# A change to a kernel

A Trainium2 kernel in raw Bass. Each change is traced through the code before it is run; then its result is given, and at the end why.

## The inputs

From the reference program:

~~~python
kernel_name = 'mk_early_fusion_d1_tok_img1024_r4_497c3c'
~~~

The reference program's inputs, by name, type and shape:

~~~text
x: float32 [64, 3, 224, 224]
txt: float32 [64, 32, 256]
L0_tok_W1: float32 [768, 256]
L0_tok_b1: float32 [256]
L0_tok_W2: float32 [256, 256]
L0_tok_b2: float32 [256]
L0_attn_ln1_w: float32 [256]
L0_attn_Wq: float32 [256, 256]
L0_attn_Wk: float32 [256, 256]
L0_attn_Wv: float32 [256, 256]
L0_attn_rel_bias: float32 [32, 16]
L0_attn_scale: float32 [16]
L0_attn_Wo: float32 [256, 256]
L0_attn_ln2_w: float32 [256]
L0_attn_W1: float32 [256, 1024]
L0_attn_W2: float32 [1024, 256]
L0_ffn_Wr: float32 [256, 8]
L0_ffn_W1: float32 [8, 256, 1024]
L0_ffn_b1: float32 [8, 1024]
L0_ffn_W2: float32 [8, 1024, 256]
L0_ffn_b2: float32 [8, 256]
~~~

## The kernel

This version passes the check below. Parts that the changes do not touch are left out, as marked.

~~~python
import concourse.bass as bass
from concourse import mybir
from contextlib import ExitStack
import numpy as np
def relative_bucket_runs(distances, buckets, max_distance):
    exact = buckets // 2
    n = np.arange(1, distances, dtype=np.int32)
    large = exact + (np.log(n.astype(np.float32) / np.float32(exact))
                     / np.float32(np.log(max_distance / exact)) * np.float32(buckets - exact)).astype(np.int32)
    bucket = np.where(n < exact, n, np.minimum(large, buckets - 1))
    runs = []
    for d, k in zip(n.tolist(), bucket.tolist()):
# ... lines 13 to 17 left out
class Chain:
    def __init__(self, eng, sem, wait_apart):
        self.wait_apart = wait_apart
        self.eng, self.sem, self.base, self.n, self.loops = eng, sem, 0, 0, []
    def step(self, ins, apart=False):
        ins.then_inc(self.sem, 1)
        self.n += 1
        value = self.base + self.n
        if apart and not isinstance(value, int):
            value = self.eng.snap(self.eng.to_reg(value))
            self.wait_apart()
        self.eng.wait_ge(self.sem, value)
    def enter(self, trip, steps):
        self.loops.append((self.base, self.n, steps))
        self.base, self.n = trip * steps + (self.base + self.n), 0
    def leave(self, trips):
        base, n, steps = self.loops.pop()
        assert self.n == steps, (self.n, steps)
        self.base, self.n = base, n + trips * steps
def early_fusion_kernel(nc, x, txt, tok_W1, tok_b1, tok_W2, tok_b2, ln1_w, Wq, Wk, Wv, rel_bias, scale, Wo,
                        ln2_w, W1, W2, Wr, fW1, fb1, fW2, fb2, out):
    F32, BF16, F16, I32, U32 = mybir.dt.float32, mybir.dt.bfloat16, mybir.dt.float16, mybir.dt.int32, mybir.dt.uint32
    ALU, ACT, AX = mybir.AluOpType, mybir.ActivationFunctionType, mybir.AxisListType
    B, C, IMG, _ = x.shape
    TXT, D = txt.shape[1], txt.shape[2]
    PS = 16
    GP = IMG // PS
    NP_ = GP * GP
    S = NP_ + TXT
    T = S // 2
# ... lines 48 to 51 left out
    W = NT * T
    NTILES = N // T
    H = scale.shape[0]
    HD = D // H
    HV = HD + 1
    HP = 64
    NBUCK = rel_bias.shape[0]
    KC = D // 128
    HID = W1.shape[1]
    MC = HID // 128
    NE = Wr.shape[1]
    CAP = max(4, -(-2 * N // NE))
    GROUPS = CAP // W
    SLOTC = CAP // T
    R = 128 // NE
    GT = NTILES // R
# ... lines 68 to 81 left out
    with ctx:
        def sb(name, shape, dt=F32, stack=ctx):
            return stack.enter_context(nc.sbuf_tensor(name, shape, dt))
        def sem(name):
            return ctx.enter_context(nc.semaphore(name))
        logits = sb("logits", [T, NTILES, NE])
        ident = sb("ident", [128, 128])
        group_ones = sb("group_ones", [128, 128])
        earlier_ones = sb("earlier_ones", [128, 128])
        diff = sb("diff", [128, 128], I32)
        difff = sb("difff", [128, 128])
        neg_half = sb("neg_half", [T, 128])
        ln_eps = sb("ln_eps", [T, 128])
        rms_eps = sb("rms_eps", [T, 128])
        tok_p = sb("tok_p", [T, 1])
        tok_pi = sb("tok_pi", [T, 1], I32)
        diff_low = sb("diff_low", [128, 128], I32)
# ... lines 99 to 104 stand in the diff
            return sb(name, shape, dt, p1)
        w1t = s1("w1t", [2 * KROW, HALF, D])
        w2t = s1("w2t", [128, KC, D])
        b1t = s1("b1t", [128, KC])
        b2t = s1("b2t", [T, D])
        wqkv = s1("wqkv", [128, KC, 3 * D])
        wo = s1("wo", [128, KC, D])
        w1m = s1("w1m", [128, KC, HID])
        w2m = s1("w2m", [128, MC, D])
# ... lines 114 to 159 left out
        def s2(name, shape, dt=F32):
            return sb(name, shape, dt)
# ... lines 162 to 175 left out
        need = s2("need", [128, 2])
        posi = s2("posi", [T, NTILES, NE], I32)
        posh = s2("posh", [T, NTILES, NE], I32)
        slot_a = s2("slot_a", [T, NE + 1, NTILES], BF16)
        slot_b = s2("slot_b", [T, NE + 1, NTILES], BF16)
        oh_b = [s2(f"oh_b{k}", [T, LT, T], BF16) for k in range(2)]
        oh_a = [s2(f"oh_a{k}", [T, LT, 2, SLOTC], BF16) for k in range(2)]
        eq_a = [s2(f"eq_a{k}", [T, LT, SLOTC], BF16) for k in range(2)]
        zero_w = s2("zero_w", [T, T], BF16)
        idx_t = s2("idx_t", [T, 32])
        idx_all = s2("idx_all", [T, (NE + 1) * 32], U32)
        idx_cur = [s2(f"idx_cur{k}", [T, NT], U32) for k in range(2)]
        we1 = [s2(f"we1_{k}", [128, KC, HID]) for k in range(2)]
# ... lines 189 to 196 stand in the diff
            return ctx.enter_context(nc.psum_tensor(name, shape, F32))
        G = [pb(f"G{k}", [128, 512]) for k in range(2)]
        SC = [pb(f"SC{k}", [128, 2, 512]) for k in range(2)]
        Y = [pb(f"Y{k}", [128, 512]) for k in range(2)]
        tok_in, qkv_in, weights_in, consts_in = sem("tok_in"), sem("qkv_in"), sem("weights_in"), sem("consts_in")
        pool_consts = sem("pool_consts")
        zrow_ready, rows_out, toeplitz_in = sem("zrow_ready"), sem("rows_out"), sem("toeplitz_in")
        table_diff, table_exp, setup_done = sem("table_diff"), sem("table_exp"), sem("setup_done")
        img_in = [sem(f"img_in{b}") for b in range(2)]
        text_in = sem("text_in")
        filled = [sem(f"filled{k}") for k in range(2)]
        evacuated = [sem(f"evacuated{k}") for k in range(2)]
        ln1_stats, ln1_scales, xs_done = sem("ln1_stats"), sem("ln1_scales"), sem("xs_done")
        qk_scaled, qk_high, qk_copied, qk_normed = sem("qk_scaled"), sem("qk_high"), sem("qk_copied"), sem("qk_normed")
        scores_done, exp_done, probs_done, pv_done, y_normed = (
            sem("scores_done"), sem("exp_done"), sem("probs_done"), sem("pv_done"), sem("y_normed"))
        h0_kept, xa_done = sem("h0_kept"), sem("xa_done")
        hy_done, y2_sums, r2_done = sem("hy_done"), sem("y2_sums"), sem("r2_done")
        ln2_stats, ln2_scales, xn2_done = sem("ln2_stats"), sem("ln2_scales"), sem("xn2_done")
        h1_stored, xn2_stored = sem("h1_stored"), sem("xn2_stored")
        dve_step, pool_step = sem("dve_step"), sem("pool_step")
        exps_done, score_ready, score_stored = sem("exps_done"), sem("score_ready"), sem("score_stored")
        shifted = sem("shifted")
        scoreT_filled, counts_ready, counts_summed = sem("scoreT_filled"), sem("counts_ready"), sem("counts_summed")
        offs_ready, offs_summed, pos_ready, posT_filled, pos_copied = (
            sem("offs_ready"), sem("offs_summed"), sem("pos_ready"), sem("posT_filled"), sem("pos_copied"))
        phase2_init = sem("phase2_init")
        onehot_ready, onehot_used, list_filled, list_done = (
            sem("onehot_ready"), sem("onehot_used"), sem("list_filled"), sem("list_done"))
        idx_ready = sem("idx_ready")
        gathered = [sem(f"gathered{k}") for k in range(2)]
        scattered = [sem(f"scattered{k}") for k in range(2)]
        expert_in = [sem(f"expert_in{k}") for k in range(2)]
        fb2_in = sem("fb2_in")
# ... lines 231 to 236 stand in the diff
            "qkv": ([("qk", 0), ("qk", 2), ("v", 0)], [("qk", 1), ("qk", 3), ("v", 1)]),
            "qkT": [("qkT", c) for c in range(H // 2)],
            "after": ([("yT", 1), ("wo", 0), ("y2T", 0)], [("yT", 0), ("wo", 1), ("y2T", 1)]),
            "router": [("x2T", 0), ("x2T", 1), ("rtT", 0), ("rt", 0)],
        }
        EARLY = 3
        w1_blocks = lambda k, lo, hi: [("w1", m) for m in range(lo, hi) if m % 2 == k]
        body = (
            [("tok2", 0)] + BANKED["after"][0] + w1_blocks(0, 0, EARLY) + BANKED["front"][0] + BANKED["qkv"][0]
            + w1_blocks(0, EARLY, MC) + [("w2", 0), ("w2", 1)] + BANKED["router"],
            [("yT", 0), ("tok2", 1)] + BANKED["after"][1][1:] + w1_blocks(1, 0, EARLY) + BANKED["front"][1]
            + w1_blocks(1, EARLY, EARLY + 1) + BANKED["qkv"][1] + w1_blocks(1, EARLY + 1, MC) + BANKED["qkT"],
# ... lines 249 to 257 left out
        class Part:
# ... lines 259 to 267 left out
            def bank(self, *key):
# ... lines 269 to 272 left out
            def wait_filled(self, eng, *key):
                eng.wait_ge(filled[self.bank(*key)], self.count(*key))
            def wait_evacuated(self, eng, *key):
                eng.wait_ge(evacuated[self.bank(*key)], self.count(*key))
            def wait_free(self, eng, *key):
                k = self.bank(*key)
                n = self.order[k].index(key)
                if self.kind != "first" or n >= 1:
                    eng.wait_ge(evacuated[k], self.base[k] + n)
# ... lines 282 to 285 left out
        def pe_block(part, key, ins):
            ins.then_inc(filled[part.bank(*key)], 1)
# ... lines 288 to 305 left out
        def pe_tok2(part, j, b):
# ... lines 307 to 314 left out
            for half in range(2):
                n = T if half == 0 else LASTP
                at = b * NP_ + half * T
# ... lines 318 to 355 left out
        def pe_scores(part, j, g, first):
# ... lines 357 to 361 left out
            for hh in range(2):
                lo = HP * hh
                rows = slice(lo, lo + HP)
# ... lines 365 to 399 left out
        def pe_w2(part, pieces):
            for n in pieces:
                b, t = n // 8, n // 4
                if n == 0:
                    for m in range(MC - 2, MC):
                        part.wait_evacuated(pe, "w1", m)
                if n % 8 == 0:
                    part.wait_free(pe, "w2", b)
                at = (t % 2) * D
# ... lines 409 to 418 left out
        for m, steps in ((0, {11: 2, 12: 1, 13: 2, 14: 2, 15: 1, 16: 3, 17: 1, 18: 2, 19: 1, 24: 1}),
                         (1, {26: 3, 27: 3, 28: 3, 29: 3, 30: 2, 31: 2})):
            at = 0
# ... lines 422 to 438 left out
        def pe_attention(part, j):
            first = part.kind == "first"
            w2 = (lambda lo: None) if first else (lambda lo: pe_w2(part, range(lo, lo + 2)))
# ... lines 442 to 489 left out
        def pe_rt(part):
            copied = part.count("rtT", 0)
            if not isinstance(copied, int):
                copied = pe.snap(pe.to_reg(copied))
                wait_apart(pe)
            pe.wait_ge(evacuated[part.bank("rtT", 0)], copied)
            for t in range(NT):
                last = pe.transpose(part.g("rt", 0)[0:T, t * NE:(t + 1) * NE], logitsT[:, t * T:(t + 1) * T],
                                    ident[0:NE, 0:NE])
            pe_block(part, ("rt", 0), last)
        G2 = [G[0], G[1], SC[0][:, 0, :], SC[0][:, 1, :]]
        BLK = {**{("w1", m): m for m in range(MC)}, ("w2", 0): MC, ("xT", 0): MC + 1, ("xT", 1): MC + 2,
# ... lines 502 to 507 stand in the diff
            return n * (NBLK // 4) + ((2 + BLK[key]) // 4 + 1)
        def wait_evacuated2(eng, n, key):
            eng.wait_ge(evacuated2[bank2(key)], count2(n, key) + 1)
        def wait_free2(eng, n, key):
            eng.wait_ge(evacuated2[bank2(key)], n * (NBLK // 4) + ((2 + BLK[key]) // 4 + 1))
        def wait_apart(eng):
            eng.wait_ge(pool_consts, 6)
        block = ctx.enter_context(nc.Block())
        @block.sync
        def _(sp):
            for half in range(2):
                for c in range(C):
                    src = tok_W1[c * PS * PS:(c + 1) * PS * PS, :].rearrange("(y x) d -> y x d", x=PS)
                    lo = half * KROW + c * PS
                    sp.dma_start(w1t[lo:lo + PS, :, :], src[:, half * HALF:(half + 1) * HALF, :]).then_inc(tok_in, 16)
            def load_images(j):
                for b in range(2):
                    for half in range(2):
                        for c in range(C):
                            lo = half * KROW + c * PS
                            src = x[2 * j + b] if isinstance(j, int) else x[bass.ds(2 * j + b, 1)].rearrange("o c y x -> (o c) y x")
                            src = src[c].rearrange("(g r) x -> r g x", r=PS)
                            n = IMG - half * HALF
                            dst = img[b][lo:lo + PS, :].rearrange("p (g x) -> p g x", x=IMG)
                            sp.dma_start(dst[:, :, 0:n], src[:, :, half * HALF:]).then_inc(img_in[b], 16)
            def load_text(j):
                if not (isinstance(j, int) and j == 0):
                    sp.wait_ge(h0_kept, j)
                    sp.wait_ge(xa_done, j)
                src = txt[2 * j:2 * j + 2] if isinstance(j, int) else txt[bass.ds(2 * j, 2)]
                sp.dma_start(h0[LASTP:T, 1:NT:2, :], src.rearrange("b s d -> s b d")).then_inc(text_in, 16)
            def store_h1(part, j):
                part.wait_evacuated(sp, "w2", 1)
                dst = out_rows[bass.ds(j * W, W)] if not isinstance(j, int) else out_rows[j * W:(j + 1) * W]
                sp.dma_start(dst.rearrange("(t p) d -> p t d", p=T), hy[:, :, :]).then_inc(h1_stored, 16)
            def store_xn2(j):
                sp.wait_ge(xn2_done, j + 2)
                dst = xd[bass.ds(j * W, W), 0:D] if not isinstance(j, int) else xd[j * W:(j + 1) * W, 0:D]
                sp.dma_start(dst.rearrange("(t p) d -> p t d", p=T), xn2[:, :, :]).then_inc(xn2_stored, 16)
            load_images(0)
            sp.dma_start(w2t[:, :, :], tok_W2.rearrange("(c p) n -> p c n", p=128)).then_inc(tok_in, 16)
            sp.dma_start(b2t[:, :], tok_b2.partition_broadcast(T)).then_inc(tok_in, 16)
            load_text(0)
            for k, src in enumerate((Wq, Wk, Wv)):
                sp.dma_start(wqkv[:, :, k * D:(k + 1) * D], src.rearrange("(c p) n -> p c n", p=128)).then_inc(qkv_in, 16)
            sp.wait_ge(zrow_ready, 1)
            pitch = 2 * S - 1 + T
            sp.dma_start(bass.AP(zrow_d, 0, [[T * pitch, H], [pitch + 1, T], [1, 2 * S - 1]]),
                         zrow[:, :].unsqueeze(1).to_broadcast([H, T, 2 * S - 1])).then_inc(rows_out, 16)
            sp.dma_start(mrow_d[:, :], mrow[:, :]).then_inc(rows_out, 16)
            sp.wait_ge(rows_out, 32)
            toep = lambda h, n: bass.AP(zrow_d, h * T * pitch + S - 1, [[pitch, T], [T * pitch, H // 2], [1, n]])
            mx = lambda h, o, n: bass.AP(mrow_d, h * S + o, [[0, T], [S, H // 2], [1, n]])
            for k in range(2):
                h = k * (H // 2)
                m = mtmp[k][:, 0:H // 2 * QW].rearrange("p (h q) -> p h q", q=QW)
                sp.dma_start(bias_t[:, h:h + H // 2, 0:S], toep(h, S)).then_inc(toeplitz_in, 16)
                sp.dma_start(bias_t[:, h:h + H // 2, S:QW], toep(h, T)).then_inc(toeplitz_in, 16)
                sp.dma_start(m[:, :, 0:S], mx(h, 0, S)).then_inc(toeplitz_in, 16)
                sp.dma_start(m[:, :, S:QW], mx(h, T, T)).then_inc(toeplitz_in, 16)
            for dst, src in ((wo, Wo), (w1m, W1), (w2m, W2), (wr, Wr)):
                sp.dma_start(dst[:, :, :], src.rearrange("(c p) n -> p c n", p=128)).then_inc(weights_in, 16)
            first = Part("first", 0)
            first.wait_filled(sp, "tok1", 1)
            load_images(1)
            load_text(1)
            first.wait_filled(sp, "next", 1)
            load_images(2)
            with sp.Fori(1, PAIRS - 2) as i:
                part = Part("body", i)
                load_text(i + 1)
                store_h1(part, i - 1)
                store_xn2(i - 1)
                part.wait_filled(sp, "next", 1)
                load_images(i + 2)
            load_text(PAIRS - 1)
            for i, kind in ((PAIRS - 2, "body"), (PAIRS - 1, "final"), (PAIRS, "last")):
# ... lines 585 to 601 stand in the diff
        @block.tensor
        def _(eng):
            pe.wait_ge(tok_in, 16 * (2 * C + 2))
            pe.wait_ge(pool_consts, 6)
            part = Part("first", 0)
            for m in range(KC):
# ... lines 608 to 637 left out
            for m in range(MC):
# ... lines 639 to 644 left out
            pe_rt(part)
            pe.wait_ge(score_ready, 2)
            for g in range(GT):
                last = pe.transpose(SC[1][:, g // 4, (g % 4) * T:(g % 4 + 1) * T], by_group[:, g, :],
                                    ident[0:T, 0:T])
            last.then_inc(scoreT_filled, 1)
# ... lines 651 to 656 stand in the diff
            pe.wait_ge(offs_ready, 1)
            pe.matmul(Y[1][:, 3:4], earlier_ones[:, :], cnt[:, 3:4], start=True, stop=True).then_inc(offs_summed, 1)
            pe.wait_ge(pos_ready, 1)
            for g in range(GT):
                last = pe.transpose(SC[1][0:T, g // 4, (g % 4) * 128:(g % 4 + 1) * 128], rank[:, g * T:(g + 1) * T],
                                    ident[:, :])
            last.then_inc(posT_filled, 1)
            def clear_list():
                pe.matmul(Y[0][0:T, 0:2 * SLOTC], zero_w[:, :], iota_b[:, 0:2 * SLOTC],
                          start=True, stop=False, skip_group_check=True)
            def list_part(k, n):
                pe.wait_ge(onehot_ready, n + 1)
                for t in range(LT):
                    last = pe.matmul(Y[0][0:T, 0:2 * SLOTC], oh_b[k][:, t, :],
# ... lines 671 to 673 left out
            def row_transposes(k, banks):
                for c in range(KC):
                    for t in range(NT):
                        last = pe.transpose(G2[banks[c]][:, t * T:(t + 1) * T], xg[k][:, t, c * 128:(c + 1) * 128],
                                            ident[0:T, 0:T])
                    last.then_inc(filled2[banks[c]], 1)
            def w1_block(eb, n, m):
# ... lines 681 to 688 stand in the diff
                for m in range(MC // 2):
                    w1_block(eb, n, m)
# ... lines 691 to 698 stand in the diff
                        for c in range(KC):
                            wait_free2(pe, n, ("xT", c))
                        row_transposes(1 - k, [bank2(("xT", c)) for c in range(KC)])
                    key = ("w2", b)
                    wait_free2(pe, n, key)
# ... lines 704 to 712 stand in the diff
            pe.wait_ge(onehot_ready, 1)
            clear_list()
            for p in range(GROUPS):
                list_part(p % 2, p)
            pe.wait_ge(gathered[0], 16 * NT)
            row_transposes(0, [0, 1])
            for c in range(KC):
                pe.wait_ge(evacuated2[c], 2)
# ... lines 721 to 727 stand in the diff
                        for k in range(2):
                            group(eb, e * (GROUPS // 2) + q, k)
        act = nc.scalar
        def act_evacuate(part, key, dst, cols=W):
            part.wait_filled(act, *key)
            act.copy(dst, part.g(*key)[0:dst.shape[0], 0:cols]).then_inc(evacuated[part.bank(*key)], 1)
        @block.scalar
        def _(eng):
            with nc.allow_non_contiguous_dma(reason="small vectors of weights"):
                act.dma_start(relb[:, :], rel_bias.rearrange("k h -> h k")).then_inc(consts_in, 16)
                act.dma_start(sc_col[:, :], scale.rearrange("(h o) -> h o", o=1)).then_inc(consts_in, 16)
                act.dma_start(sc_bc[:, :], scale.partition_broadcast(T)).then_inc(consts_in, 16)
# ... lines 740 to 742 left out
                for e in range(NE):
                    act.dma_start(fb1c[:, e, :], fb1[e].rearrange("(m p) -> p m", p=128)).then_inc(consts_in, 16)
            def qkT_evacuate(eng, part, c):
                part.wait_filled(eng, "qkT", c)
                eng.copy(qkT[:, c, :, :].rearrange("p s w -> p (s w)"),
                         part.g("qkT", c)[:, 0:W].bitcast(F16)).then_inc(evacuated[part.bank("qkT", c)], 1)
            def silu(part, key):
                part.wait_filled(act, *key)
                act.activation(hid[:, key[1], :], part.g(*key)[:, 0:2 * NP_], ACT.Silu,
                               bias=b1t[:, key[1]:key[1] + 1]).then_inc(evacuated[part.bank(*key)], 1)
# ... lines 753 to 755 left out
            def queries_keys(part, j):
# ... lines 757 to 760 left out
                for b in range(2):
                    part.wait_filled(act, "v", b)
                    src = part.g("v", b)[0:T, :].rearrange("p (t h d) -> p t h d", t=2, d=HD)
                    act.copy(v1[:, 2 * b:2 * b + 2, :, 0:HD], src).then_inc(evacuated[part.bank("v", b)], 1)
            def high_parts(j, tiles):
                for t in tiles:
                    act.wait_ge(qk_scaled, NT * j + (t + 1))
                    src = qkraw[:, t, :].rearrange("p (h d) -> p h d", d=HD)
                    act.copy(qkp[:, t, :, 0:HD], src).then_inc(qk_high, 1)
            def exps(part, j):
                first = part.kind == "first"
                qkT_evacuate(act, part, 0)
                for g in range(NG):
# ... lines 774 to 776 left out
                    act.activation(p0[g % 2][:, :, :], SC[g % 2][0:T, :, 0:QW], ACT.Exp).then_inc(exp_done, 1)
# ... lines 778 to 784 left out
            def squares(part):
                for b in range(2):
                    part.wait_evacuated(act, "wo", b)
                    for half in range(2):
                        t = 2 * b + half
                        last = act.activation(junk[:, t, :], y2[:, t, :], ACT.Square, scale=D ** -0.5,
                                              accum_out=ss2[:, t:t + 1])
# ... lines 792 to 795 left out
            def relu(part, ms):
                for m in ms:
                    part.wait_filled(act, "w1", m)
                    act.activation(hT[:, m, :], part.g("w1", m)[:, 0:W], ACT.Relu).then_inc(evacuated[part.bank("w1", m)], 1)
# ... lines 800 to 814 left out
            def iteration(part, i):
# ... lines 816 to 824 left out
                relu(part, [MC - 2])
                high_parts(i, range(3, NT))
                relu(part, [MC - 1])
                exps(part, i)
            with eng.Fori(1, PAIRS - 1) as i:
# ... lines 830 to 832 left out
            yT_evacuate(part)
            y2_transposed(part)
            squares(part)
            relu(part, range(4))
            for c in range(KC):
# ... lines 838 to 857 stand in the diff
            chain = Chain(dve, dve_step, lambda: wait_apart(dve))
            step = chain.step
            dve.wait_ge(pool_consts, 6)
            dve.tensor_scalar(diff_low[:, :], diff[:, :], NE - 1, None, ALU.bitwise_and)
            step(dve.tensor_scalar(difff[:, :], diff[:, :], 128.0, None, ALU.is_gt))
            step(dve.tensor_scalar(group_ones[:, :], diff_low[:, :], 0.0, None, ALU.is_equal))
            dve.tensor_tensor(earlier_ones[:, :], difff[:, :], group_ones[:, :], ALU.mult)
# ... lines 865 to 907 left out
            def evacuate(part, key, dst, cols=W):
                part.wait_filled(dve, *key)
                dve.tensor_copy(dst, part.g(*key)[0:dst.shape[0], 0:cols]).then_inc(evacuated[part.bank(*key)], 1)
# ... lines 911 to 917 left out
            def front_a(part, j, first):
                if not first:
                    dve.wait_ge(h0_kept, j)
                for b in range(2):
                    part.wait_filled(dve, "tok2", b)
                    dve.tensor_tensor(h0[:, 2 * b, :], part.g("tok2", b)[0:T, 0:D], b2t[:, :], ALU.add)
                    dve.tensor_tensor(h0[0:LASTP, 2 * b + 1, :], part.g("tok2", b)[0:LASTP, D:2 * D],
                                      b2t[0:LASTP, :], ALU.add).then_inc(evacuated[part.bank("tok2", b)], 1)
# ... lines 926 to 942 left out
            def qk_norm(part, j):
# ... lines 944 to 963 left out
                for t in range(NT):
                    dve.wait_ge(qk_high, NT * j + (t + 1))
                    for s, at in ((0, HD), (H, 2 * HD)):
                        src = qkraw[:, t, s * HD:(s + H) * HD].rearrange("p (h d) -> p h d", d=HD)
# ... lines 968 to 986 left out
            def relu(part, ms):
                for m in ms:
                    part.wait_filled(dve, "w1", m)
                    dve.tensor_scalar(hT[:, m, :], part.g("w1", m)[:, 0:W], 0.0, None,
                                      ALU.max).then_inc(evacuated[part.bank("w1", m)], 1)
            def mlp_out(part, j, b):
                dve.wait_ge(r2_done, j + 1)
                dve.wait_ge(hy_done, 2 * (j + 1))
                part.wait_filled(dve, "w2", b)
                for half in range(2):
                    t = 2 * b + half
                    last = dve.scalar_tensor_tensor(hy[:, t, :], part.g("w2", b)[0:T, half * D:(half + 1) * D],
                                                    r2[:, t:t + 1], hy[:, t, :], ALU.mult, ALU.add)
                last.then_inc(evacuated[part.bank("w2", b)], 1)
                if b == 1:
                    part.wait_evacuated(dve, "w2", b)
# ... lines 1003 to 1012 left out
            def router_out(part, j):
                part.wait_filled(dve, "rt", 0)
                at = NT * j
                dst = logits[:, at:at + NT, :] if isinstance(j, int) else logits[:, bass.ds(at, NT), :]
                dve.tensor_copy(dst, part.g("rt", 0)[0:T, 0:NT * NE].rearrange(
                    "p (t e) -> p t e", e=NE)).then_inc(evacuated[part.bank("rt", 0)], 1)
            def tail(part, j):
                for b in range(2):
                    part.wait_filled(dve, "wo", b)
                    dve.tensor_tensor(y2[:, 2 * b:2 * b + 2, :], part.g("wo", b)[0:T, :].rearrange("p (t d) -> p t d", d=D),
                                      xa[:, 2 * b:2 * b + 2, :], ALU.add).then_inc(evacuated[part.bank("wo", b)], 1)
            def masked_probs(part, j):
                first = part.kind == "first"
                qkT_evacuate(part, 1)
                for g in range(NG):
# ... lines 1028 to 1031 left out
                    dve.tensor_tensor(pm[g % 2][:, :, :], p0[g % 2][:, :, :], bias_t[:, 2 * pair:2 * pair + 2, :],
                                      ALU.mult).then_inc(probs_done, 1)
# ... lines 1034 to 1068 left out
            relu(part, range(4, MC))
# ... lines 1070 to 1073 left out
            router_out(part, j)
            part.wait_evacuated(dve, "rt", 0)
            dve.wait_ge(h1_stored, 16 * (PAIRS + 1))
            dve.wait_ge(xn2_stored, 16 * (PAIRS + 1))
            dve.reduce_max(smax[:, :], logits[:, :, :], AX.X).then_inc(phase2_init, 1)
            dve.wait_ge(phase2_init, 1)
# ... lines 1080 to 1085 stand in the diff
            step(dve.memset(zero_w[:, :], 0.0))
            step(dve.tensor_copy(biti[:, :], bitv[:, :]))
            dve.wait_ge(exps_done, 1)
            step(dve.reduce_sum(smax[:, :], score[:, :, :], AX.X))
            step(dve.reciprocal(smax[:, :], smax[:, :]))
            dve.tensor_tensor(score[:, :, :], score[:, :, :], smax[:, :].unsqueeze(2).to_broadcast([T, NTILES, NE]),
                              ALU.mult).then_inc(score_ready, 1)
# ... lines 1093 to 1099 left out
            with eng.Fori(0, 30) as k:
                chain.enter(k, 5)
                step(dve.tensor_tensor(cand[:, :], thr[:, :], biti[:, :], ALU.bitwise_or))
                dve.tensor_scalar(hit[:, :], scoreT[:, :], cand[:, :].bitcast(F32), None, ALU.is_ge, ALU.add,
                                  accum_out=cnt[:, 0:1]).then_inc(counts_ready, 1)
# ... lines 1105 to 1112 left out
            dve.tensor_scalar(equal[:, :], scoreT[:, :], tf, None, ALU.is_equal, ALU.add,
                              accum_out=cnt[:, 2:3]).then_inc(counts_ready, 1)
# ... lines 1115 to 1120 left out
            dve.scalar_tensor_tensor(above[:, :], above[:, :], 0.0, hit[:, :], ALU.add, ALU.add,
                                     accum_out=cnt[:, 3:4]).then_inc(offs_ready, 1)
# ... lines 1123 to 1126 left out
            dve.tensor_scalar(rank[:, :], rank[:, :], -1.0, None, ALU.add).then_inc(pos_ready, 1)
            dve.wait_ge(posT_filled, 1)
            for k in range(2):
                src = SC[1][0:T, k, :].rearrange("p (g r e) -> p g r e", g=GT // 2, e=NE)
# ... lines 1131 to 1139 left out
            def onehots(k, n, tile_at, wait=True):
# ... lines 1141 to 1143 left out
                as_ = flat_a[:, bass.ds(n * LT, LT)].unsqueeze(2).to_broadcast([T, LT, SLOTC])
                ts = iota_b[:, bass.ds(tile_at, LT)].unsqueeze(2).to_broadcast([T, LT, SLOTC])
                dve.tensor_tensor(oh_b[k][:, :, :], bs, iota_b[:, 0:T].unsqueeze(1).to_broadcast([T, LT, T]), ALU.is_equal)
                step(dve.tensor_tensor(eq_a[k][:, :, :], as_, iota_b[:, 0:SLOTC].unsqueeze(1).to_broadcast([T, LT, SLOTC]),
                                       ALU.is_equal))
                dve.tensor_scalar(oh_a[k][:, :, 0, :], eq_a[k][:, :, :], tok_p[:, 0:1], None, ALU.mult)
                dve.tensor_tensor(oh_a[k][:, :, 1, :], eq_a[k][:, :, :], ts, ALU.mult).then_inc(onehot_ready, 1)
            def close_list(e):
                dve.wait_ge(onehot_used, (e + 1) * GROUPS)
                step(dve.tensor_scalar(idx_t[:, :], Y[0][0:T, SLOTC:2 * SLOTC], float(T), None, ALU.mult))
                dst = idx_all[:, bass.ds(e * SLOTC, SLOTC)]
                dve.tensor_tensor(dst, idx_t[:, :], Y[0][0:T, 0:SLOTC], ALU.add).then_inc(list_done, 1)
# ... lines 1156 to 1175 stand in the diff
                        last = dve.tensor_scalar(contrib[k][:, t, :], biased[:, half, :],
                                                 xg[k][:, t, bass.ds(e + D, 1)], None, ALU.mult)
                    if b == 1:
# ... lines 1179 to 1197 stand in the diff
            chain = Chain(pool, pool_step, lambda: wait_apart(pool))
            step = chain.step
            for s in (xn2_stored, h1_stored):
# ... lines 1201 to 1206 stand in the diff
            step(pool.memset(first_col[:, :], 0.0))
            pool.memset(first_col[:, 0:1], 1.0).then_inc(pool_consts, 1)
            pool.memset(ln_eps[:, :], LN_EPS)
            pool.memset(rms_eps[:, :], RMS_EPS)
            pool.memset(neg_half[:, :], -0.5).then_inc(pool_consts, 1)
# ... lines 1212 to 1215 left out
            def rsqrt(dst, src, n):
                return pool.tensor_tensor(dst, src, neg_half[0:T, 0:n], ALU.pow)
            def first_norm(j):
# ... lines 1219 to 1225 left out
                pool.tensor_tensor(lt[:, 5, :], lt[:, 4, :], lt[:, 1, :], ALU.mult).then_inc(ln1_scales, 1)
            def residuals(part, j):
                pool.wait_ge(h1_stored, 16 * (j + 1))
                pool.wait_ge(xn2_done, j + 1)
                for b in range(2):
                    part.wait_evacuated(pool, "wo", b)
                    ts = slice(2 * b, 2 * b + 2)
                    pool.tensor_tensor(hy[:, ts, :], y2[:, ts, :], h0_copy[:, ts, :], ALU.add).then_inc(hy_done, 1)
# ... lines 1234 to 1243 left out
            def high_parts_again(j):
                for t in range(NT):
# ... lines 1246 to 1250 left out
                    src = qkraw[:, t, 0:D].rearrange("p (h d) -> p h d", d=HD)
# ... lines 1252 to 1271 left out
            def gather(n, k):
                step(pool.tensor_copy(idx_cur[k][:, :], idx_all[:, bass.ds(n * NT, NT)]), apart=True)
                for t in range(NT):
                    pool.indirect_dma_start(
                        out=xg[k][:, t, :], out_offset=None, in_=xd[:, :],
                        in_offset=bass.IndirectOffsetOnAxis(ap=idx_cur[k][:, t:t + 1], axis=0)).then_inc(gathered[k], 16)
            def scatter(n, k):
# ... lines 1279 to 1284 left out
                for t in range(NT):
                    pool.indirect_dma_start(
                        out=out_rows, out_offset=bass.IndirectOffsetOnAxis(ap=idx_cur[k][:, t:t + 1], axis=0),
                        in_=contrib[k][:, t, :], in_offset=None, compute_op=ALU.add).then_inc(scattered[k], 16)
            def group(half_n, k):
                n = half_n * 2 + k
                pool.wait_ge(contrib_done, n + 1)
                before = (half_n + k) * (16 * NT)
                if not isinstance(before, int) or before:
                    pool.wait_ge(scattered[1 - k], before)
                gather(n + 1, 1 - k)
                scatter(n, k)
            def expert(e, first):
# ... lines 1298 to 1311 left out
                half_n = e * (GROUPS // 2) + (GROUPS // 2 - 1)
# ... lines 1313 to 1343 left out
    for i, (shape, dtype) in enumerate(_OUTS):
# ... lines 1345 to 1349 left out
~~~

## The check

Each version is built for the chip and then run in the instruction-level simulator with its race detector on. The run must end, and the outputs must be finite and agree with the reference within bounds. A version can fail by a data race, a semaphore race, a deadlock, NaN or inf, wrong values, a read of memory that it has not written, or a refusal by the build. The simulator fills memory that was never written with NaN and refuses most reads of bytes that still belong to an earlier tile.

## Change 1, to the kernel above

~~~diff
--- before.py
+++ after.py
@@ -99,6 +99,7 @@
         iota_i = sb("iota_i", [T, 128], I32)
         iota_b = sb("iota_b", [T, 128], BF16)
         first_col = sb("first_col", [T, T])
+        all_ones = sb("all_ones", [128, 128])
         fb1c = sb("fb1c", [128, NE, MC])
         p1 = ExitStack()
         def s1(name, shape, dt=F32):
@@ -189,8 +190,17 @@
         we2 = [s2(f"we2_{k}", [128, MC, D]) for k in range(2)]
         fb2b = s2("fb2b", [T, NE, D])
         xg = [s2(f"xg{k}", [T, NT, XW]) for k in range(2)]
-        xgT = s2("xgT", [128, KC, W])
+        xgT = s2("xgT", [128, 2, KC, W], F16)
         hTe = s2("hTe", [128, MC, W])
+        hTs = s2("hTs", [128, 2, MC, W], F16)
+        ws1 = [s2(f"ws1_{k}", [128, 2, KC, HID], F16) for k in range(2)]
+        ws2 = [s2(f"ws2_{k}", [128, 2, MC, D], F16) for k in range(2)]
+        sumsq = s2("sumsq", [128, 3, NE])
+        b1sq = s2("b1sq", [128, NE, MC])
+        norms = s2("norms", [128, 3, NE])
+        half_exp = s2("half_exp", [128, 3, NE], I32)
+        scales = s2("scales", [128, 3, NE], I32)
+        unscales = s2("unscales", [128, 4, NE], I32)
         biased = s2("biased", [T, 2, D])
         contrib = [s2(f"contrib{k}", [T, NT, D]) for k in range(2)]
         def pb(name, shape):
@@ -231,6 +241,9 @@
         filled2 = [sem(f"filled2_{k}") for k in range(4)]
         evacuated2 = [sem(f"evacuated2_{k}") for k in range(4)]
         contrib_done = sem("contrib_done")
+        squares_done, norms_summed, scales_ready = sem("squares_done"), sem("norms_summed"), sem("scales_ready")
+        split_high, split_done = sem("split_high"), sem("split_done")
+        h_high, h_split, x_high = sem("h_high"), sem("h_split"), sem("x_high")
         QKV = [("qk", 0), ("qk", 1), ("qk", 2), ("qk", 3), ("v", 0), ("v", 1)]
         BANKED = {
             "front": ([("xsT", 1)], [("xsT", 0)]),
@@ -502,6 +515,19 @@
                ("w2", 1): MC + 3}
         NBLK = len(BLK)
         assert NBLK % 4 == 0
+        PARTS = ((0, 0), (0, 1), (1, 0))
+        LOADS = NE // 2 * 32
+        PIECES = 8
+        def piece(buffers, p):
+            flat = buffers[p // 4].rearrange("p a b -> p (a b)")
+            n = flat.shape[1] // 4
+            return flat[:, (p % 4) * n:(p % 4 + 1) * n]
+        def split_pieces(eb, part, p):
+            return piece((ws1[eb][:, part, :, :], ws2[eb][:, part, :, :]), p)
+        def scale_at(tensor, kind, e, rows=128):
+            flat = tensor[0:rows, :, :].rearrange("p k e -> p (k e)").bitcast(F32)
+            at = e + kind * NE
+            return flat[:, at:at + 1] if isinstance(at, int) else flat[:, bass.ds(at, 1)]
         def bank2(key):
             return (2 + BLK[key]) % 4
         def count2(n, key):
@@ -585,17 +611,24 @@
                 store_h1(Part(kind, i), i - 1)
                 store_xn2(i - 1)
             sp.wait_ge(phase2_init, 1)
+            def load_expert(e):
+                src = min(e, NE - 1)
+                sp.dma_start(we1[e % 2][:, :, :], fW1[src].rearrange("(c p) n -> p c n", p=128)).then_inc(expert_in[e % 2], 16)
+                sp.dma_start(we2[e % 2][:, :, :], fW2[src].rearrange("(c p) n -> p c n", p=128)).then_inc(expert_in[e % 2], 16)
             for e in range(2):
-                sp.dma_start(we1[e][:, :, :], fW1[e].rearrange("(c p) n -> p c n", p=128)).then_inc(expert_in[e], 16)
-                sp.dma_start(we2[e][:, :, :], fW2[e].rearrange("(c p) n -> p c n", p=128)).then_inc(expert_in[e], 16)
+                load_expert(e)
             sp.dma_start(fb2b[:, :, :], fb2.partition_broadcast(T)).then_inc(fb2_in, 16)
             sp.wait_ge(score_ready, 1)
             sp.dma_start(xd[:, D:XW].rearrange("(t p) e -> p t e", p=T), score[:, :, :]).then_inc(score_stored, 16)
             for e in range(2, NE):
-                n = (e - 2) * GROUPS + GROUPS - 1
-                sp.wait_ge(filled2[bank2(("w2", 1))], count2(n, ("w2", 1)))
-                sp.dma_start(we1[e % 2][:, :, :], fW1[e].rearrange("(c p) n -> p c n", p=128)).then_inc(expert_in[e % 2], 16)
-                sp.dma_start(we2[e % 2][:, :, :], fW2[e].rearrange("(c p) n -> p c n", p=128)).then_inc(expert_in[e % 2], 16)
+                sp.wait_ge(squares_done, 2 * (e - 1))
+                load_expert(e)
+            for e in range(2):
+                sp.wait_ge(squares_done, 2 * (NE - 1 + e))
+                load_expert(e)
+            for e in range(2, NE + 1):
+                sp.wait_ge(split_done, PIECES * (e - 1))
+                load_expert(e)
             sp.wait_ge(h1_stored, 16 * (PAIRS + 1))
             sp.wait_ge(xn2_stored, 16 * (PAIRS + 1))
             sp.wait_ge(score_stored, 16)
@@ -651,6 +684,9 @@
             with eng.Fori(0, 30) as k:
                 pe.wait_ge(counts_ready, k + 1)
                 pe.matmul(Y[1][:, 0:1], group_ones[:, :], cnt[:, 0:1], start=True, stop=True).then_inc(counts_summed, 1)
+            pe.wait_ge(squares_done, 2 * NE)
+            pe.matmul(SC[0][:, 1, 0:3 * NE], all_ones[:, :], sumsq[:, :, :].rearrange("p k e -> p (k e)"),
+                      start=True, stop=True).then_inc(norms_summed, 1)
             pe.wait_ge(counts_ready, 31)
             pe.matmul(Y[1][:, 1:2], group_ones[:, :], cnt[:, 1:2], start=True, stop=True)
             pe.matmul(Y[1][:, 2:3], earlier_ones[:, :], cnt[:, 2:3], start=True, stop=True).then_inc(offs_summed, 1)
@@ -681,8 +717,9 @@
                 key = ("w1", m)
                 wait_free2(pe, n, key)
                 for c in range(KC):
-                    last = pe.matmul(G2[bank2(key)][:, 0:W], we1[eb][:, c, m * 128:(m + 1) * 128], xgT[:, c, :],
-                                     start=c == 0, stop=c == KC - 1)
+                    for i, (wp, xp) in enumerate(PARTS):
+                        last = pe.matmul(G2[bank2(key)][:, 0:W], ws1[eb][:, wp, c, m * 128:(m + 1) * 128], xgT[:, xp, c, :],
+                                         start=c == 0 and i == 0, stop=c == KC - 1 and i == len(PARTS) - 1)
                 last.then_inc(filled2[bank2(key)], 1)
             def group(eb, half_n, k):
                 n = half_n * 2 + k
@@ -691,8 +728,7 @@
                 list_part(k, n + GROUPS)
                 for m in range(MC // 2, MC):
                     w1_block(eb, n, m)
-                for m in range(MC - 4, MC):
-                    wait_evacuated2(pe, n, ("w1", m))
+                pe.wait_ge(h_split, (n + 2) * MC)
                 for b in range(2):
                     if b == 1:
                         pe.wait_ge(gathered[1 - k], (half_n + (1 + k)) * (16 * NT))
@@ -704,9 +740,10 @@
                     for half in range(2):
                         t = 2 * b + half
                         for m in range(MC):
-                            last = pe.matmul(G2[bank2(key)][0:T, half * D:(half + 1) * D],
-                                             hTe[:, m, t * T:(t + 1) * T], we2[eb][:, m, :],
-                                             start=m == 0, stop=m == MC - 1)
+                            for i, (hp, wp) in enumerate(PARTS):
+                                last = pe.matmul(G2[bank2(key)][0:T, half * D:(half + 1) * D],
+                                                 hTs[:, hp, m, t * T:(t + 1) * T], ws2[eb][:, wp, m, :],
+                                                 start=m == 0 and i == 0, stop=m == MC - 1 and i == len(PARTS) - 1)
                     last.then_inc(filled2[bank2(key)], 1)
                 for c in range(KC):
                     wait_evacuated2(pe, n, ("xT", c))
@@ -721,7 +758,7 @@
             with eng.Fori(0, NE // 2) as E:
                 for eb in range(2):
                     e = E * 2 + eb
-                    pe.wait_ge(expert_in[eb], (E + 1) * 32)
+                    pe.wait_ge(split_done, (e + 1) * PIECES)
                     pe.wait_ge(list_done, e + 1)
                     clear_list()
                     with eng.Fori(0, GROUPS // 2) as q:
@@ -838,20 +875,55 @@
                 x2_transposed(part, c)
             act.wait_ge(shifted, 1)
             act.activation(score[:, :, :], score[:, :, :], ACT.Exp).then_inc(exps_done, 1)
-            act.wait_ge(filled2[0], 1)
-            act.copy(xgT[:, 0, :], G2[0][:, 0:W]).then_inc(evacuated2[0], 1)
-            with eng.Fori(0, NE) as e:
-                with eng.Fori(0, GROUPS) as g:
-                    n = e * GROUPS + g
-                    for m in range(MC):
-                        key = ("w1", m)
-                        act.wait_ge(filled2[bank2(key)], count2(n, key))
-                        bias = fb1c[:, :, :].rearrange("p e m -> p (e m)")[:, bass.ds(e * MC + m, 1)]
-                        act.activation(hTe[:, m, :], G2[bank2(key)][:, 0:W], ACT.Gelu,
-                                       bias=bias).then_inc(evacuated2[bank2(key)], 1)
-                    key = ("xT", 0)
+            for e in range(NE):
+                act.wait_ge(expert_in[e % 2], 32 * (e // 2 + 1))
+                for k, w in enumerate((we1, we2)):
+                    if e or k:
+                        act.wait_ge(squares_done, 2 * e + k)
+                    src = w[e % 2][:, :, :].rearrange("p a b -> p (a b)")
+                    act.activation(hTe[:, :, :].rearrange("p m w -> p (m w)")[:, 0:src.shape[1]], src, ACT.Square,
+                                   accum_out=sumsq[:, k, e:e + 1]).then_inc(squares_done, 1)
+            def split_piece(eb, e, p):
+                act.activation(split_pieces(eb, 0, p), piece((we1[eb][:, :, :], we2[eb][:, :, :]), p), ACT.Identity,
+                               scale=scale_at(scales, p // 4, e)).then_inc(split_high, 1)
+            act.wait_ge(scales_ready, 1)
+            act.wait_ge(expert_in[0], LOADS + 32)
+            for p in range(PIECES):
+                split_piece(0, 0, p)
+            for c in range(KC):
+                act.wait_ge(filled2[c], 1)
+                act.copy(xgT[:, 0, c, :], G2[c][:, 0:W]).then_inc(x_high, 1)
+            def group(e, n, split):
+                def high(m):
+                    key = ("w1", m)
+                    copied = act.snap(act.to_reg(count2(n, key) + 1))
+                    wait_apart(act)
+                    act.wait_ge(evacuated2[bank2(key)], copied)
+                    act.activation(hTs[:, 0, m, :], hTe[:, m, :], ACT.Identity,
+                                   scale=scale_at(scales, 2, e)).then_inc(h_high, 1)
+                act.wait_ge(h_split, (n + 1) * MC)
+                for m in range(MC):
+                    key = ("w1", m)
                     act.wait_ge(filled2[bank2(key)], count2(n, key))
-                    act.copy(xgT[:, 0, :], G2[bank2(key)][:, 0:W]).then_inc(evacuated2[bank2(key)], 1)
+                    bias = fb1c[:, :, :].rearrange("p e m -> p (e m)")[:, bass.ds(e * MC + m, 1)]
+                    act.activation(hTe[:, m, :], G2[bank2(key)][:, 0:W], ACT.Gelu, bias=bias,
+                                   scale=scale_at(unscales, 0, e)).then_inc(evacuated2[bank2(key)], 1)
+                    if m:
+                        high(m - 1)
+                    if split is not None:
+                        split_piece(split, e + 1, m)
+                high(MC - 1)
+                for c in range(KC):
+                    key = ("xT", c)
+                    act.wait_ge(filled2[bank2(key)], count2(n, key))
+                    act.copy(xgT[:, 0, c, :], G2[bank2(key)][:, 0:W]).then_inc(x_high, 1)
+            with eng.Fori(0, NE // 2) as E:
+                for eb in range(2):
+                    e = E * 2 + eb
+                    with eng.Fori(0, GROUPS - 1) as g:
+                        group(e, e * GROUPS + g, None)
+                    act.wait_ge(expert_in[1 - eb], (E + (1 + eb)) * 32 + LOADS)
+                    group(e, e * GROUPS + (GROUPS - 1), 1 - eb)
         dve = nc.vector
         @block.vector
         def _(eng):
@@ -1080,6 +1152,9 @@
             dve.tensor_tensor(score[:, :, :], logits[:, :, :], smax[:, :].unsqueeze(2).to_broadcast([T, NTILES, NE]),
                               ALU.subtract).then_inc(shifted, 1)
             dve.memset(bitv[:, :], float(1 << 29))
+            step(dve.tensor_tensor(b1sq[:, :, :], fb1c[:, :, :], fb1c[:, :, :], ALU.mult))
+            dve.reduce_sum(sumsq[:, 2, :], b1sq[:, :, :], AX.X)
+            dve.memset(all_ones[:, :], 1.0)
             dve.memset(thr[:, :], 0)
             dve.memset(slot_a[:, NE, :], 0.0)
             dve.memset(slot_b[:, NE, :], -1.0)
@@ -1156,20 +1231,51 @@
             for p in range(GROUPS):
                 onehots(p % 2, p, p * LT, wait=p >= 2)
             close_list(0)
-            dve.wait_ge(filled2[1], 1)
-            dve.tensor_copy(xgT[:, 1, :], G2[1][:, 0:W]).then_inc(evacuated2[1], 1)
+            dve.wait_ge(norms_summed, 1)
+            step(dve.tensor_copy(norms[:, :, :], SC[0][:, 1, 0:3 * NE].rearrange("p (k e) -> p k e", e=NE)))
+            step(dve.tensor_scalar(norms[:, 2, :], norms[:, 2, :], 2.0, None, ALU.mult))
+            step(dve.scalar_tensor_tensor(norms[:, 2, :], norms[:, 0, :], 512.0, norms[:, 2, :], ALU.mult, ALU.add))
+            step(dve.tensor_scalar(half_exp[:, :, :], norms[:, :, :].bitcast(I32), 23, None, ALU.arith_shift_right))
+            step(dve.tensor_scalar(half_exp[:, :, :], half_exp[:, :, :], 1.0, None, ALU.add))
+            step(dve.tensor_scalar(half_exp[:, :, :], half_exp[:, :, :], 1, None, ALU.arith_shift_right))
+            step(dve.tensor_scalar(scales[:, :, :], half_exp[:, :, :], -float(1 << 23), float(204 << 23), ALU.mult, ALU.add))
+            step(dve.tensor_scalar(unscales[:, 0:3, :], half_exp[:, :, :], float(1 << 23), float(50 << 23), ALU.mult, ALU.add))
+            dve.tensor_tensor(unscales[:, 3, :].bitcast(F32), unscales[:, 1, :].bitcast(F32),
+                              unscales[:, 2, :].bitcast(F32), ALU.mult).then_inc(scales_ready, 1)
+            dve.wait_ge(scales_ready, 1)
+            def split_low(eb, e, p):
+                dve.wait_ge(split_high, e * PIECES + (p + 1))
+                dve.scalar_tensor_tensor(split_pieces(eb, 1, p), piece((we1[eb][:, :, :], we2[eb][:, :, :]), p), scale_at(scales, p // 4, e),
+                                         split_pieces(eb, 0, p), ALU.mult, ALU.subtract).then_inc(split_done, 1)
+            def x_low(c, bank, n):
+                dve.wait_ge(x_high, n * KC + (c + 1))
+                dve.tensor_tensor(xgT[:, 1, c, :], G2[bank][:, 0:W], xgT[:, 0, c, :],
+                                  ALU.subtract).then_inc(evacuated2[bank], 1)
+            for p in range(PIECES):
+                split_low(0, 0, p)
+            for c in range(KC):
+                x_low(c, c, 0)
             dve.wait_ge(fb2_in, 16)
-            def group(e, half_n, k, q, last_of_expert):
+            def group(e, eb, half_n, k, q, last_of_expert):
                 n = half_n * 2 + k
+                def h_low(m):
+                    dve.wait_ge(h_high, n * MC + (m + 1))
+                    dve.scalar_tensor_tensor(hTs[:, 1, m, :], hTe[:, m, :], scale_at(scales, 2, e), hTs[:, 0, m, :],
+                                             ALU.mult, ALU.subtract).then_inc(h_split, 1)
+                    if last_of_expert:
+                        split_low(1 - eb, e + 1, m)
                 onehots(k, n + GROUPS, (q * 2 + k) * LT)
+                for m in range(MC):
+                    h_low(m)
                 if last_of_expert:
                     close_list(e + 1)
                 for b in range(2):
                     key = ("w2", b)
                     dve.wait_ge(filled2[bank2(key)], count2(n, key))
                     bias = fb2b[:, :, :].rearrange("p e d -> p (e d)")[:, bass.ds(e * D, D)]
-                    dve.tensor_tensor(biased[:, :, :], G2[bank2(key)][0:T, :].rearrange("p (t d) -> p t d", d=D),
-                                      bias.unsqueeze(1).to_broadcast([T, 2, D]), ALU.add).then_inc(evacuated2[bank2(key)], 1)
+                    dve.scalar_tensor_tensor(biased[:, :, :], G2[bank2(key)][0:T, :].rearrange("p (t d) -> p t d", d=D),
+                                             scale_at(unscales, 3, e, T), bias.unsqueeze(1).to_broadcast([T, 2, D]),
+                                             ALU.mult, ALU.add).then_inc(evacuated2[bank2(key)], 1)
                     wait_evacuated2(dve, n, key)
                     for half in range(2):
                         t = 2 * b + half
@@ -1179,19 +1285,20 @@
                         last.then_inc(contrib_done, 1)
                     else:
                         step(last)
-                        key = ("xT", 1)
-                        dve.wait_ge(filled2[bank2(key)], count2(n, key))
-                        dve.tensor_copy(xgT[:, 1, :], G2[bank2(key)][:, 0:W]).then_inc(evacuated2[bank2(key)], 1)
-            with eng.Fori(0, NE) as e:
-                chain.enter(e, 2 * GROUPS + 1)
-                with eng.Fori(0, GROUPS // 2 - 1) as q:
-                    chain.enter(q, 4)
+                        for c in range(KC):
+                            x_low(c, bank2(("xT", c)), n + 1)
+            with eng.Fori(0, NE // 2) as E:
+                chain.enter(E, 2 * (2 * GROUPS + 1))
+                for eb in range(2):
+                    e = E * 2 + eb
+                    with eng.Fori(0, GROUPS // 2 - 1) as q:
+                        chain.enter(q, 4)
+                        for k in range(2):
+                            group(e, eb, e * (GROUPS // 2) + q, k, q, False)
+                    chain.leave(GROUPS // 2 - 1)
                     for k in range(2):
-                        group(e, e * (GROUPS // 2) + q, k, q, False)
-                chain.leave(GROUPS // 2 - 1)
-                for k in range(2):
-                    group(e, e * (GROUPS // 2) + (GROUPS // 2 - 1), k, GROUPS // 2 - 1, k == 1)
-            chain.leave(NE)
+                        group(e, eb, e * (GROUPS // 2) + (GROUPS // 2 - 1), k, GROUPS // 2 - 1, k == 1)
+            chain.leave(NE // 2)
         pool = nc.gpsimd
         @block.gpsimd
         def _(eng):
@@ -1201,6 +1308,7 @@
                 pool.sem_inc(s, 16)
             for s in (xn2_done, contrib_done, *evacuated2):
                 pool.sem_inc(s, 1)
+            pool.sem_inc(h_split, MC)
             step(pool.memset(ident[:, :], 0.0))
             pool.affine_select(out=ident[:, :], in_=ident[:, :], compare_op=ALU.not_equal, fill=1.0, base=0,
                                pattern=[[-1, 128]], channel_multiplier=1).then_inc(pool_consts, 1)
~~~

### Trace

1. Hunks in order.
 - `all_ones` is added (persistent).
 - `xgT` becomes a high/low F16 pair. `hTs`, `ws1`, `ws2` and the small tables `sumsq` to `unscales` are added.
 - Eight semaphores are added.
 - Helpers `piece`, `split_pieces` and `scale_at` are added.
 - SP loads every expert twice, plus a ninth dummy load.
 - PE gains a norms matmul into `SC[0][:, 1]`, three-product matmuls, a `h_split` wait and a `split_done` wait.
 - ACT gains squares, splits, `high` and both `xT` copies.
 - DVE gains `b1sq`, the `all_ones` memset, the scale arithmetic, `split_low`, `x_low`, `h_low` and an expert loop taken in pairs.
 - Pool adds `sem_inc(h_split, MC)`.

2. Sizes. `D:2 * D` in a 512-column bank gives D=256, KC=2. `idx_t` has 32 columns, so SLOTC=32, and with NT=4, GROUPS=8. NBLK=MC+4 divisible by 4 and eight `PIECES` indexed by m give MC=8, HID=1024. NE=8 fits GT=8. LOADS is 128. Pieces are 2048/4=512 columns on both weight buffers, so all shapes agree.

3. Space. `xgT` keeps its bytes. `hTs` adds 32·W (at most 16 KiB), `ws1` 16 KiB, `ws2` 16 KiB: about 48 KiB. The printed phase-two buffers (weights 32 KiB, `hTe` up to 16, `fb2b` 8, `xg` and `contrib` about 16, one-hots and positions about 25) plus this growth stay under the roughly 208 KiB usable. Lines 162-175 are left out, so the exact sum cannot be formed. This remains a risk.

4. First weight pass. ACT waits `expert_in[e % 2]` at 32·(e//2+1): e=0 takes 32, e=6 takes 128. SP reloads buffer 0 for e=2 after `squares_done` 2, buffer 1 for e=7 after 12. Two loads of one parity are never in flight together. Second pass: expert 0 after 14 (squares of 6 done), expert 1 after 16. Then e=2 waits `split_done` 8 and e=8 waits 56. Does `hTe` as scratch collide? 2048 columns fit in 8W for W at least 256, and each Square waits for the preceding one. The first Gelu comes after `scales_ready`, which follows `norms_summed`, which follows 16 squares.

5. Norms matmul. Who writes its inputs? ACT writes kinds 0 and 1 (`squares_done` 16). DVE writes `sumsq[:, 2, :]` and `all_ones` before the 30 `counts_ready` increments that PE has already waited for. `b1sq` reads `fb1c`, loaded on `consts_in`; the DVE wait for that is in left-out lines, or comes through ACT. Bank 3 is next written by w1 block 1, after PE waits `split_done` 8, which DVE raises after its norms copy. No bank conflict.

6. Scale arithmetic. For a norm near 2^k the biased exponent is 127+k, and `half_exp` is about 64+k/2. Scale exponent 204−64−k/2=140−k/2 gives 2^(13−k/2); unscale 50+64+k/2 gives its inverse. The integers are small multiples of 2^23 and below 2^31, so fp32 arithmetic is exact. The Trainium skill's VectorE pages make bit shifts raw and exact, so shifting the bits by 23 holds. A scaled matrix has norm around 2^13 to 2^14, so F16 cannot overflow. For h, |h|² ≤ 2(256·n0 + b²) with normalised rows, matching `512.0` and `2.0`. Gelu takes `unscales` kind 0; the output takes kind 3 = kind 1 · kind 2. The dropped low·low term is about 2^-22 relative.

7. Does the dummy expert index run out? e+1=8 with kind 0 reads column 8, with kind 1 column 16, of 24. Both are in bounds and finite; the result goes to `ws[0]`, which no matmul reads after that. ACT's last wait is `expert_in[0]` ≥ 5·32+128=288; buffer 0 gets four first-pass loads plus experts 0,2,4,6,8, exactly 288. For E=0, eb=0 the wait is `expert_in[1]` 160, expert 1's second load.

8. Is `ws[1-eb]` overwritten while read? In the last group of e ACT waits `filled2` for w1 0 before its first split. The Trainium skill's TensorE page has matmuls completing in program order, so expert e−1 is finished. `split_low` follows `split_high`, at (e+1)·8+m+1 for the next expert. PE waits `(e + 1) * PIECES`: 8, 16, ..., 64. The ninth set needs no reader.

9. Hidden layer. Group n=0: ACT waits `h_split` 8, from Pool. Gelu 0 then Gelu 1, then `high(0)` after evacuated2 count2+1, its own earlier increment. Could another increment meet this? Bank 2 receives w1 0, w1 4, w2 0; w1 4 is ACT's own and later, w2 0 needs all eight lows. Bank 3's `xT` 0 is now DVE's, but PE refills that bank only after `wait_free2`. DVE waits `h_high` n·8+m+1 and raises `h_split` to 8+8(n+1), exactly PE's `(n + 2) * MC`. At n=63 that is 520 on both sides. The next group's ACT waits the same count, so `hTe` and `hTs` high are free of DVE, and `filled2` for w1 frees them of PE's w2 reads. The four removed `wait_evacuated2` calls are covered, since each low follows a Gelu.

10. Input tiles. At start ACT copies G2[0], G2[1] after `filled2` 1 (`x_high` 1, 2); `x_low` raises evacuated2[0] and [1] to 2, PE's wait. In group n ACT's copies raise `x_high` to 2(n+1)+c+1, which `x_low(..., n + 1)` awaits. PE's transposes follow all w1 reads of `xgT`, so neither copy overwrites live data. ACT and DVE never read one bank together, because DVE waits on the copy's completion.

11. Deadlock hunt in a group. PE: w1 0-3, list part (needs onehots, which DVE issues first), w1 4-7, lows, w2 0, transposes, w2 1. DVE: onehots, lows, `close_list`, w2 0, `x_low`, w2 1. ACT: Gelus and highs, then xT copies. `close_list` needs list parts that PE passed earlier. In the last group splits need only `expert_in`, loaded after `split_done` 8e, already reached. No cycle. Before the loop, PE's norms matmul needs loads and ACT only; DVE's `norms_summed` wait comes after `close_list(0)`, whose PE work follows the norms matmul.

12. Chain count: a group makes 2 steps (onehots, `step(last)`). An expert makes 3·4+2·2+1=17, two make 34, equal to `2 * (2 * GROUPS + 1)`, so the assertion holds. The eight `snap` calls per ACT group body, four bodies, are 32; whether the builder frees such registers is not printed.

13. Operand legality: the operands of the three-product matmuls are both F16; `scale` and scalar pointers are F32 `[P, 1]`; DVE's `scalar_tensor_tensor` takes one PSUM tensor; `x_low` has one PSUM and one SBUF input; Pool touches no PSUM. Identity and Square are filler in every table set.

14. Weighing. No fault follows from the printed lines. The riskiest new access is the write of `ws[1-eb]` during an expert's last group, closed by ACT's `filled2` wait for w1 0 and PE's `split_done` wait. What remains is space and ACT registers in unseen parts. The forecast is a pass.

Verdict before the run: it passes the check (chance of passing: 77 in 100).

### Result

The version passed the check.

## Why change 1 passed

A near version failed with a data race:

~~~text
PsumBankConflict: PSUM bank conflict (core 0): DVE READ(Y1) and the earlier PE WRITE(Y1) both use PSUM bank 7, partitions 0-31, and nothing orders them: the earlier instruction is PE instruction #12071 and engine DVE is only synchronized with PE instructions through #12070.
Prior Instruction I-1901 :  PE Matmult wait:S[squares_done]>=16 out=[dt.float32@Y1_set+8:[[512, 128], [1, 24]]] in=[dt.float32@sumsq_set:[[24, 128], [1, 24]], dt.float32@all_ones_set:[[128, 128], [1, 128]]] start_tensor_calc=True stop_tensor_calc=True tile_size=(128, 128) tile_position=(0, 0)  update:S[norms_summed]++1
[cut]
~~~

From that version to this one:

~~~diff
--- before.py
+++ after.py
@@ -686,5 +686,5 @@
                 pe.matmul(Y[1][:, 0:1], group_ones[:, :], cnt[:, 0:1], start=True, stop=True).then_inc(counts_summed, 1)
             pe.wait_ge(squares_done, 2 * NE)
-            pe.matmul(Y[1][:, 8:8 + 3 * NE], all_ones[:, :], sumsq[:, :, :].rearrange("p k e -> p (k e)"),
+            pe.matmul(SC[0][:, 1, 0:3 * NE], all_ones[:, :], sumsq[:, :, :].rearrange("p k e -> p (k e)"),
                       start=True, stop=True).then_inc(norms_summed, 1)
             pe.wait_ge(counts_ready, 31)
@@ -896,5 +896,8 @@
             def group(e, n, split):
                 def high(m):
-                    wait_evacuated2(act, n, ("w1", m))
+                    key = ("w1", m)
+                    copied = act.snap(act.to_reg(count2(n, key) + 1))
+                    wait_apart(act)
+                    act.wait_ge(evacuated2[bank2(key)], copied)
                     act.activation(hTs[:, 0, m, :], hTe[:, m, :], ACT.Identity,
                                    scale=scale_at(scales, 2, e)).then_inc(h_high, 1)
@@ -1230,5 +1233,5 @@
             close_list(0)
             dve.wait_ge(norms_summed, 1)
-            step(dve.tensor_copy(norms[:, :, :], Y[1][:, 8:8 + 3 * NE].rearrange("p (k e) -> p k e", e=NE)))
+            step(dve.tensor_copy(norms[:, :, :], SC[0][:, 1, 0:3 * NE].rearrange("p (k e) -> p k e", e=NE)))
             step(dve.tensor_scalar(norms[:, 2, :], norms[:, 2, :], 2.0, None, ALU.mult))
             step(dve.scalar_tensor_tensor(norms[:, 2, :], norms[:, 0, :], 512.0, norms[:, 2, :], ALU.mult, ALU.add))
~~~

The place most easily broken is the bank that receives the added norms matmul. In the near version it wrote `Y[1][:, 8:8 + 3 * NE]`, straight after the count loop's `pe.matmul(Y[1][:, 0:1], ...)`. The message names this write, `Y1_set+8`, against a DVE read of Y1, both in bank 7. DVE was synchronized only through PE #12070, likely the last count matmul, while the norms matmul is #12071. The DVE read is likely that of the last count; its line is left out. PE's wait on `squares_done` can already be met, so nothing holds #12071 back. Disjoint columns do not help: the Trainium skill's PSUM page makes bank and 32-partition quadrant the unit of collision, and the message applies it.

This version writes `SC[0][:, 1, 0:3 * NE]`, bank 3, and DVE copies it after `dve.wait_ge(norms_summed, 1)`. The earlier ACT Exp readers of SC precede the Squares in ACT's queue, and PE waits for all 16 `squares_done`. Bank 3's next printed writer is w1 block 1, behind `pe.wait_ge(split_done, (e + 1) * PIECES)`, which is at least 8. DVE raises that only after its norms copy. The diff also changes how `high` waits in ACT's `group`; the message does not concern that wait, and the run does not show whether the check needed it. On a chip the near order risks `PSUM_COLLISION` (not run).

The trace in hindsight. The forecast was right. Step 5 decided it, through the bank's next writer; it did not check the bank's earlier readers.

False, or more than the pages say: step 6, "make bit shifts raw and exact": the skill page names logical shifts as exact, and the code uses `ALU.arith_shift_right`; the exponents it derives are right. Step 11, the norms matmul "needs loads and ACT only": it also follows 30 `counts_ready` increments from DVE and reads DVE's `sumsq[:, 2, :]` and `all_ones`. Step 13, "Identity and Square are filler in every table set": the page lists relu, copy, identity and abs, not Square.

Steps 3, 5 and 12 leaned on left-out lines or builder behaviour. The result settles space, the 32 snapped registers and the `fb1c` wait for the checker.

To carry over. When a matmul is added beside an existing exchange between PE and another engine, look up its PSUM bank and check that every earlier reader and the next writer of that bank and quadrant is ordered with it, whatever columns they use.
